# Shared-expert weight prefetch moved from the start of the mixing block to its last chunks, with small tidying of the stage code

A Trainium2 kernel in raw Bass, reviewed for correctness before it was run.

## The reference

~~~python
import numpy as np
import jax
import jax.numpy as jnp
def _softmax(x, axis=-1):
    return jax.nn.softmax(x, axis=axis)
def _gelu(x):
    return jax.nn.gelu(x, approximate=True)
def _silu(x):
    return jax.nn.silu(x)
def _sigmoid(x):
    return jax.nn.sigmoid(x)
def _layernorm(x, axis=-1, eps=1e-05):
    m = jnp.mean(x, axis=axis, keepdims=True)
    v = jnp.var(x, axis=axis, keepdims=True)
    return (x - m) / jnp.sqrt(v + eps)
def _scatter_add(tgt, idx, src, axis=0):
    return tgt.at[idx].add(src)
def _segment_sum(src, seg, n):
    return jax.ops.segment_sum(src, seg, n)
kernel_name = 'mk_flamingo_gated_d1_seqx_r2_fcca64'
def setup_inputs(seed: int=0):
    np.random.seed(seed)
    _w = jnp.asarray
    def _rec_inputs():
        import jax
        import jax.numpy as jnp
        _rk = jax.random.key(seed)
        x = -0.0002928 + 1 * jax.random.normal(jax.random.fold_in(_rk, 1), (8, 512, 1024), jnp.float32)
        _lenS = 512 - jax.random.randint(jax.random.fold_in(_rk, 7), (8,), 0, max(1, 512 // 4) + 1, jnp.int32)
        _lenS2 = 512 - jax.random.randint(jax.random.fold_in(_rk, 8), (8,), 0, max(1, 512 // 4) + 1, jnp.int32)
        _ctx_2048P = jax.random.normal(jax.random.fold_in(_rk, 11), (8, 16, 1024), jnp.float32)
        _ctx_2048c = jax.random.dirichlet(jax.random.fold_in(_rk, 511), 0.3 * jnp.ones((16,), jnp.float32), (8, 512))
        _ctx_2048t = jnp.einsum('bsk,bkd->bsd', _ctx_2048c, _ctx_2048P)
        _ctx_2048t = _ctx_2048t * jax.lax.rsqrt(jnp.mean(jnp.square(_ctx_2048t)) + 1e-12) * 0.953939
        ctx_2048 = -1.39393e-06 + 0.999914 * (_ctx_2048t + 0.3 * jax.random.normal(jax.random.fold_in(_rk, 611), (8, 512, 1024), jnp.float32))
        _g = jax.random.normal(jax.random.fold_in(_rk, 9001), (2, 1), jnp.float32)
        _g = jnp.sign(_g) * jnp.maximum(jnp.abs(_g), 1.0) + (_g == 0) * 1.0
        g_xattn = _g[0]
        g_ffn = _g[1]
        return (x, ctx_2048, g_xattn, g_ffn)
    x, ctx_2048, g_xattn, g_ffn = _rec_inputs()
    def _L0_xattn_setup():
        import jax, jax.numpy as jnp
        import numpy as np
        B, S, E, NH = (2, 512, 1024, 16)
        DH = E // NH
        EPS = 1e-06
        def _mlstm_forward(q, k, v, Wi, bi, Wf, bf, ln_scale):
            b, s, e = q.shape
            nh = Wi.shape[1]
            dh = e // nh
            x = jnp.concatenate([q, k, v], axis=-1)
            ig = (x @ Wi + bi).transpose(0, 2, 1)[..., None]
            fg = (x @ Wf + bf).transpose(0, 2, 1)[..., None]
            split = lambda t: t.reshape(b, s, nh, dh).transpose(0, 2, 1, 3)
            qh, kh, vh = (split(q), split(k), split(v))
            log_f = jax.nn.log_sigmoid(fg)
            log_f_cum = jnp.concatenate([jnp.zeros((b, nh, 1, 1), q.dtype), jnp.cumsum(log_f, axis=2)], axis=2)
            fg_mat = log_f_cum - jnp.transpose(log_f_cum, (0, 1, 3, 2))
            ltr = jnp.tril(jnp.ones((s, s), dtype=bool))
            log_fg = jnp.where(ltr, fg_mat[:, :, 1:, 1:], -jnp.inf)
            log_D = log_fg + jnp.transpose(ig, (0, 1, 3, 2))
            max_log_D = jnp.max(log_D, axis=-1, keepdims=True)
            D = jnp.exp(log_D - max_log_D)
            qk = jnp.einsum('bhsd,bhtd->bhst', qh, kh) / jnp.sqrt(jnp.asarray(dh, q.dtype))
            C = qk * D
            normalizer = jnp.maximum(jnp.abs(C.sum(-1, keepdims=True)), jnp.exp(-max_log_D))
            Cn = C / (normalizer + EPS)
            h = jnp.einsum('bhst,bhtd->bhsd', Cn, vh)
            mu = h.mean(-1, keepdims=True)
            var = ((h - mu) ** 2).mean(-1, keepdims=True)
            hn = (h - mu) * jax.lax.rsqrt(var + EPS)
            hn = hn * ln_scale.reshape(1, nh, 1, dh)
            return hn.transpose(0, 2, 1, 3).reshape(b, s, e)
        key = jax.random.key(seed)
        ks = jax.random.split(key, 6)
        q = jax.random.normal(ks[0], (B, S, E), dtype=jnp.float32)
        k = jax.random.normal(ks[1], (B, S, E), dtype=jnp.float32)
        v = jax.random.normal(ks[2], (B, S, E), dtype=jnp.float32)
        Wi = jax.random.normal(ks[3], (3 * E, NH), dtype=jnp.float32) * 0.02
        bi = jax.random.normal(ks[4], (NH,), dtype=jnp.float32) * 0.1
        Wf = jax.random.normal(ks[5], (3 * E, NH), dtype=jnp.float32) * 0.02
        bf = jnp.linspace(3.0, 6.0, NH, dtype=jnp.float32)
        ln_scale = jnp.ones((E,), dtype=jnp.float32)
        return {'q': q, 'k': k, 'v': v, 'Wi': Wi, 'bi': bi, 'Wf': Wf, 'bf': bf, 'ln_scale': ln_scale}
    _L0_xattn_all = _L0_xattn_setup()
    _L0_xattn_in = {k: v for k, v in _L0_xattn_all.items() if k in ('Wi', 'bi', 'Wf', 'bf', 'ln_scale')}
    del _L0_xattn_all
    def _L0_ffn_setup():
        import jax, jax.numpy as jnp
        import numpy as np
        B, S, D = (2, 1024, 1024)
        E, TOP_K = (16, 2)
        F_EXP, F_SH = (512, 1024)
        def _reference_tuple_inner(hidden_states, router_w, gate_w, up_w, down_w, shared_gate_w, shared_up_w, shared_down_w):
            b, s, d = hidden_states.shape
            flat = hidden_states.reshape(-1, d)
            T = flat.shape[0]
            router_logits = flat @ router_w.T
            probs = jax.nn.softmax(router_logits, axis=-1)
            topk_w, topk_idx = jax.lax.top_k(probs, TOP_K)
            topk_w = topk_w / jnp.sum(topk_w, axis=-1, keepdims=True)
            shared = jax.nn.silu(flat @ shared_gate_w) * (flat @ shared_up_w) @ shared_down_w
            flat_idx = topk_idx.reshape(-1)
            flat_w = topk_w.reshape(-1)
            token_ids = jnp.repeat(jnp.arange(T), TOP_K)
            order = jnp.argsort(flat_idx)
            sorted_tok = token_ids[order]
            sorted_w = flat_w[order]
            group_sizes = jnp.bincount(flat_idx, length=E).astype(jnp.int32)
            xs = flat[sorted_tok]
            g = jax.lax.ragged_dot(xs, gate_w, group_sizes)
            u = jax.lax.ragged_dot(xs, up_w, group_sizes)
            h = jax.nn.silu(g) * u
            dn = jax.lax.ragged_dot(h, down_w, group_sizes)
            routed = jnp.zeros_like(flat).at[sorted_tok].add(sorted_w[:, None] * dn)
            output = (shared + routed).reshape(b, s, d)
            return (output, router_logits)
        key = jax.random.key(seed)
        ks = jax.random.split(key, 8)
        scale = 0.02
        return {'hidden_states': jax.random.normal(ks[0], (B, S, D), jnp.float32), 'router_w': jax.random.normal(ks[1], (E, D), jnp.float32) * scale, 'gate_w': jax.random.normal(ks[2], (E, D, F_EXP), jnp.float32) * scale, 'up_w': jax.random.normal(ks[3], (E, D, F_EXP), jnp.float32) * scale, 'down_w': jax.random.normal(ks[4], (E, F_EXP, D), jnp.float32) * scale, 'shared_gate_w': jax.random.normal(ks[5], (D, F_SH), jnp.float32) * scale, 'shared_up_w': jax.random.normal(ks[6], (D, F_SH), jnp.float32) * scale, 'shared_down_w': jax.random.normal(ks[7], (F_SH, D), jnp.float32) * scale}
    _L0_ffn_all = _L0_ffn_setup()
    _L0_ffn_in = {k: v for k, v in _L0_ffn_all.items() if k in ('router_w', 'gate_w', 'up_w', 'down_w', 'shared_gate_w', 'shared_up_w', 'shared_down_w')}
    del _L0_ffn_all
    return {'x': x, 'ctx_2048': ctx_2048, 'g_xattn': g_xattn, 'g_ffn': g_ffn, 'L0_xattn_Wi': _L0_xattn_in['Wi'], 'L0_xattn_bi': _L0_xattn_in['bi'], 'L0_xattn_Wf': _L0_xattn_in['Wf'], 'L0_xattn_bf': _L0_xattn_in['bf'], 'L0_xattn_ln_scale': _L0_xattn_in['ln_scale'], 'L0_ffn_router_w': _L0_ffn_in['router_w'], 'L0_ffn_gate_w': _L0_ffn_in['gate_w'], 'L0_ffn_up_w': _L0_ffn_in['up_w'], 'L0_ffn_down_w': _L0_ffn_in['down_w'], 'L0_ffn_shared_gate_w': _L0_ffn_in['shared_gate_w'], 'L0_ffn_shared_up_w': _L0_ffn_in['shared_up_w'], 'L0_ffn_shared_down_w': _L0_ffn_in['shared_down_w']}
def reference(x, ctx_2048, g_xattn, g_ffn, L0_xattn_Wi, L0_xattn_bi, L0_xattn_Wf, L0_xattn_bf, L0_xattn_ln_scale, L0_ffn_router_w, L0_ffn_gate_w, L0_ffn_up_w, L0_ffn_down_w, L0_ffn_shared_gate_w, L0_ffn_shared_up_w, L0_ffn_shared_down_w):
    import jax
    import jax.numpy as jnp
    def _L0_xattn_ref(q, k, v, Wi, bi, Wf, bf, ln_scale):
        import jax, jax.numpy as jnp
        import numpy as np
        B, S, E, NH = (2, 512, 1024, 16)
        DH = E // NH
        EPS = 1e-06
        def _mlstm_forward(q, k, v, Wi, bi, Wf, bf, ln_scale):
            b, s, e = q.shape
            nh = Wi.shape[1]
            dh = e // nh
            x = jnp.concatenate([q, k, v], axis=-1)
            ig = (x @ Wi + bi).transpose(0, 2, 1)[..., None]
            fg = (x @ Wf + bf).transpose(0, 2, 1)[..., None]
            split = lambda t: t.reshape(b, s, nh, dh).transpose(0, 2, 1, 3)
            qh, kh, vh = (split(q), split(k), split(v))
            log_f = jax.nn.log_sigmoid(fg)
            log_f_cum = jnp.concatenate([jnp.zeros((b, nh, 1, 1), q.dtype), jnp.cumsum(log_f, axis=2)], axis=2)
            fg_mat = log_f_cum - jnp.transpose(log_f_cum, (0, 1, 3, 2))
            ltr = jnp.tril(jnp.ones((s, s), dtype=bool))
            log_fg = jnp.where(ltr, fg_mat[:, :, 1:, 1:], -jnp.inf)
            log_D = log_fg + jnp.transpose(ig, (0, 1, 3, 2))
            max_log_D = jnp.max(log_D, axis=-1, keepdims=True)
            D = jnp.exp(log_D - max_log_D)
            qk = jnp.einsum('bhsd,bhtd->bhst', qh, kh) / jnp.sqrt(jnp.asarray(dh, q.dtype))
            C = qk * D
            normalizer = jnp.maximum(jnp.abs(C.sum(-1, keepdims=True)), jnp.exp(-max_log_D))
            Cn = C / (normalizer + EPS)
            h = jnp.einsum('bhst,bhtd->bhsd', Cn, vh)
            mu = h.mean(-1, keepdims=True)
            var = ((h - mu) ** 2).mean(-1, keepdims=True)
            hn = (h - mu) * jax.lax.rsqrt(var + EPS)
            hn = hn * ln_scale.reshape(1, nh, 1, dh)
            return hn.transpose(0, 2, 1, 3).reshape(b, s, e)
        return _mlstm_forward(q, k, v, Wi, bi, Wf, bf, ln_scale)
    def _L0_ffn_ref(hidden_states, router_w, gate_w, up_w, down_w, shared_gate_w, shared_up_w, shared_down_w):
        import jax, jax.numpy as jnp
        import numpy as np
        B, S, D = (2, 1024, 1024)
        E, TOP_K = (16, 2)
        F_EXP, F_SH = (512, 1024)
        def _reference_tuple_inner(hidden_states, router_w, gate_w, up_w, down_w, shared_gate_w, shared_up_w, shared_down_w):
            b, s, d = hidden_states.shape
            flat = hidden_states.reshape(-1, d)
            T = flat.shape[0]
            router_logits = flat @ router_w.T
            probs = jax.nn.softmax(router_logits, axis=-1)
            topk_w, topk_idx = jax.lax.top_k(probs, TOP_K)
            topk_w = topk_w / jnp.sum(topk_w, axis=-1, keepdims=True)
            shared = jax.nn.silu(flat @ shared_gate_w) * (flat @ shared_up_w) @ shared_down_w
            flat_idx = topk_idx.reshape(-1)
            flat_w = topk_w.reshape(-1)
            token_ids = jnp.repeat(jnp.arange(T), TOP_K)
            order = jnp.argsort(flat_idx)
            sorted_tok = token_ids[order]
            sorted_w = flat_w[order]
            group_sizes = jnp.bincount(flat_idx, length=E).astype(jnp.int32)
            xs = flat[sorted_tok]
            g = jax.lax.ragged_dot(xs, gate_w, group_sizes)
            u = jax.lax.ragged_dot(xs, up_w, group_sizes)
            h = jax.nn.silu(g) * u
            dn = jax.lax.ragged_dot(h, down_w, group_sizes)
            routed = jnp.zeros_like(flat).at[sorted_tok].add(sorted_w[:, None] * dn)
            output = (shared + routed).reshape(b, s, d)
            return (output, router_logits)
        return _reference_tuple_inner(hidden_states, router_w, gate_w, up_w, down_w, shared_gate_w, shared_up_w, shared_down_w)[0]
    x = x + jnp.tanh(g_xattn[0]) * _L0_xattn_ref(_layernorm(x, axis=-1), ctx_2048, ctx_2048, L0_xattn_Wi, L0_xattn_bi, L0_xattn_Wf, L0_xattn_bf, L0_xattn_ln_scale)
    x = x + jnp.tanh(g_ffn[0]) * _L0_ffn_ref(_layernorm(x, axis=-1), L0_ffn_router_w, L0_ffn_gate_w, L0_ffn_up_w, L0_ffn_down_w, L0_ffn_shared_gate_w, L0_ffn_shared_up_w, L0_ffn_shared_down_w)
    return x
_drawn_inputs = setup_inputs
def setup_inputs(seed=0):
    import zlib
    import numpy as np
    out = dict(_drawn_inputs(seed))
    spreads = {'L0_xattn_ln_scale': (1.0, 0.2)}
    factors = {'L0_xattn_bi': 64.0}
    for name, (base, spread) in spreads.items():
        noise = np.random.default_rng([zlib.crc32(name.encode()), seed]).standard_normal(out[name].shape)
        drawn = base * np.exp(spread * noise) if base else spread * noise
        out[name] = jnp.asarray(drawn.astype(out[name].dtype))
    for name, factor in factors.items():
        out[name] = (out[name] * factor).astype(out[name].dtype)
    return out
~~~

## The kernel before

This version passed the check below.

Parts that the change does not touch are left out, as marked.

~~~python
from contextlib import ExitStack
import numpy as np
import concourse.bass as bass
from concourse import mybir
from concourse.alu_op_type import AluOpType as ALU
P = 128
B, S, D = 8, 512, 1024
T = B * S
NH, DH = 16, 64
NE, FE, FS = 16, 512, 1024
KD = D // P
NCH = T // P
CPB = S // P
HV = DH + 1
HG = 4
NG = NH // HG
LN_EPS, H_EPS = 1e-5, 1e-6
MIN_TILES = 2
MAX_TILES = 2 * T // P + MIN_TILES * NE + 2
CAP = T
PIECES = 12
GUP = 8
NEG = -3.0e38
DVE_PER_BATCH = 146
def ge(eng, sem, n):
    if isinstance(n, int) and n <= 0:
        return
    eng.wait_ge(sem, n)
def ge_apart(eng, past, *waits):
    for sem, n in waits:
        ge(eng, sem, n)
    eng.sem_inc(past, 1)
class Chain:
    def __init__(self, eng, sem):
        self.eng, self.sem, self.base, self.n = eng, sem, 0, 0
    def step(self, ins):
        ins.then_inc(self.sem, 1)
        self.n += 1
    def settle(self):
        self.eng.wait_ge(self.sem, self.base + self.n)
    def settle_apart(self, past):
        ge_apart(self.eng, past, (self.sem, self.base + self.n))
    def link(self, ins):
        self.step(ins)
        self.settle()
def mix_block(nc, t, keep):
    f32, f32r, i32, u32 = mybir.dt.float32, mybir.dt.float32r, mybir.dt.int32, mybir.dt.uint32
    ACT, AX = mybir.ActivationFunctionType, mybir.AxisListType
    with ExitStack() as ctx:
        def sb(name, shape, dt=f32):
            return ctx.enter_context(nc.sbuf_tensor(name, shape, dt))
        def pb(name, shape, dt=f32):
            return ctx.enter_context(nc.psum_tensor(name, shape, dt))
        def sem(name):
            return ctx.enter_context(nc.semaphore(name))
# ... lines 56 to 138 left out
        lg_ps, hot_rdy, rank_ps, pos_rdy = sem("lg_ps"), sem("hot_rdy"), sem("rank_ps"), sem("pos_rdy")
        top_rdy, ew_rdy = sem("top_rdy"), sem("ew_rdy")
        x_rows = t["x"].rearrange("(c p) d -> c p d", p=P)
        ctx_rows = t["ctx"].rearrange("(c p) (h d) -> c p h d", p=P, h=NH)
        x1_rows = t["x1"].rearrange("(c p) d -> c p d", p=P)
        xn_rows = t["xn"].rearrange("(c p) d -> c p d", p=P)
        TURN = ("A1", "B0", "D1", "B1", "A3", "E1", "B2", "A4", "B3", "A5", "E2",
                "A6", "C1", "A7", "E3", "B4", "A8", "L1", "Q1", "A9", "C2", "E4")
        OFFSET = {"L": 2, "Q": 2, "A": 1, "B": 0, "C": -1, "D": -2, "E": -2}
        def schedule(eng, chain, stages, fori):
            def turn(b, j):
                for stage, part in TURN:
                    at = j + OFFSET[stage]
                    where = (b + at // CPB, at % CPB) if at // CPB else (b, at)
                    if isinstance(where[0], int) and not 0 <= where[0] < B:
                        continue
                    if stage in stages:
                        stages[stage](int(part), *where)
            first = [("L", 1, 0), ("Q", 1, 0)] + [("A", part, 0) for part in range(1, 10)] + [("L", 1, 1), ("Q", 1, 1)]
            for stage, part, j in first:
                if stage in stages:
                    stages[stage](part, 0, j)
            for j in range(CPB):
                turn(0, j)
            before = chain.n if chain else 0
            with fori(1, B - 1) as b:
                if chain:
                    chain.base = (b - 1) * chain.per
                for j in range(CPB):
                    turn(b, j)
                if chain:
                    assert chain.n - before == chain.per, (chain.n - before, chain.per)
            if chain:
                chain.base = (B - 3) * chain.per
            for j in range(CPB + 2):
                turn(B - 1, j)
        def heads(g):
            return [8 * (g // 2) + g % 2 + 2 * n for n in range(HG)]
# ... lines 177 to 200 left out
        def _(sp):
            def load_x(b, j):
                c = b * CPB + j
                ge(sp, x1_rdy, c - 3)
                sp.dma_start(x[:, j, :], x_rows[c]).then_inc(x_in[j], 16)
                ge(sp, u_ps, NG * (c - 3))
                sp.dma_start(ctx_t[:, j], t["ctx_t"][c]).then_inc(ct_in[j], 16)
            def load_v(b, j):
# ... lines 209 to 211 left out
                sp.dma_start(ctx_v[:, j % 2, :, 0:DH], ctx_rows[c]).then_inc(cv_in[j % 2], 16)
            def stage_a(part, b, j):
                c = b * CPB + j
                if part == 1:
                    if isinstance(c, int) and c == 0:
                        load_x(0, 0)
                        load_x(0, 1)
                    load_v(b, j)
                    nb, nj = (b, j + 1) if j + 1 < CPB else (b + 1, 0)
                    if not (isinstance(nb, int) and nb >= B) and not (isinstance(c, int) and c == 0):
                        load_x(nb, nj)
                if part == 4:
                    ge(sp, neg_g_rdy, c + 1)
                    sp.dma_start(t["g_row"], neg_g[:, :]).then_inc(g_out, 16)
                    sp.wait_ge(g_out, 16 * c + 16)
                    ge(sp, d_rdy, NH * c)
                    sp.dma_start(gb[:, :, :], t["g_row"].rearrange("h s -> (h s)").partition_broadcast(P)
                                 ).then_inc(gb_in, 16)
            def stage_e(part, b, j):
                c = b * CPB + j
                if part == 1:
                    ge(sp, x1_rdy, c + 1)
                    sp.dma_start(x1_rows[c], x1[:, j % 2, :]).then_inc(x1_out[j % 2], 16)
                if part == 2:
                    ge(sp, xn_rdy, c + 1)
                    sp.dma_start(xn_rows[c], xn[:, j % 2, :]).then_inc(xn_out[j % 2], 16)
            sp.dma_start(w_gate[:, :, :], t["w_gate"].rearrange("(k p) n -> p k n", p=P)).then_inc(const_in, 16)
            sp.dma_start(gate_bias[:, :], t["gate_bias"].partition_broadcast(P)).then_inc(const_in, 16)
            sp.dma_start(rw[:, :, :], t["rw"].rearrange("(k p) n -> p k n", p=P)).then_inc(const_in, 16)
            sp.dma_start(lns[:, :], t["ln_scale"].partition_broadcast(P)).then_inc(const_in, 16)
            sp.dma_start(gx[:, 0:1], t["g_xattn"].partition_broadcast(P)).then_inc(const_in, 16)
            sp.dma_start(gx[:, 1:2], t["g_ffn"].partition_broadcast(P)).then_inc(const_in, 16)
            weights_in(sp, keep, expert_weights(t, NE, 0), slice(0, 3), stage_in)
            sp.wait_ge(pool_set, 1)
            sp.dma_start(t["lists"].rearrange("(p n) o -> p (n o)", p=P), zero_i[:, :]).then_inc(table_in, 16)
            schedule(sp, None, {"A": stage_a, "E": stage_e}, sp.Fori)
            for done in stage_in:
                sp.wait_ge(done, 16)
            for n in range(2):
                sp.wait_ge(x1_out[n], 16 * NCH // 2)
                sp.wait_ge(xn_out[n], 16 * NCH // 2)
        @block.gpsimd
        def _(pool):
            nc.gpsimd.memset(zero_i[:, :], 0).then_inc(pool_set, 1)
            nc.gpsimd.memset(ident[:, :], 0.0).then_inc(pool_set, 1)
            nc.gpsimd.memset(upper[:, :], 1.0).then_inc(pool_set, 1)
            nc.gpsimd.memset(headmask[:, :], 1.0).then_inc(pool_set, 1)
            nc.gpsimd.memset(mhalf[:, :], -0.5).then_inc(pool_set, 1)
            pool.wait_ge(pool_set, 5)
            nc.gpsimd.affine_select(out=ident[:, :], in_=ident[:, :], compare_op=ALU.not_equal, fill=1.0,
                                    base=0, pattern=[[-1, P]], channel_multiplier=1).then_inc(pool_set, 1)
            nc.gpsimd.affine_select(out=upper[:, :], in_=upper[:, :], compare_op=ALU.is_gt, fill=0.0,
                                    base=0, pattern=[[1, P]], channel_multiplier=-1).then_inc(pool_set, 1)
            nc.gpsimd.affine_select(out=headmask[:, :], in_=headmask[:, :], compare_op=ALU.is_ge, fill=0.0,
                                    base=0, pattern=[[-2, KD]], channel_multiplier=1).then_inc(pool_set, 1)
            pool.wait_ge(pool_set, 8)
            nc.gpsimd.affine_select(out=headmask[:, :], in_=headmask[:, :], compare_op=ALU.is_ge, fill=0.0,
                                    base=1, pattern=[[2, KD]], channel_multiplier=-1).then_inc(pool_set, 1)
            nc.gpsimd.iota(tok_all[:, :], pattern=[[P, NCH]], base=0, channel_multiplier=1).then_inc(pool_set, 1)
            nc.gpsimd.iota(iota_e[:, :], pattern=[[1, NE]], base=0, channel_multiplier=0,
                           allow_small_or_imprecise_dtypes=True).then_inc(pool_set, 1)
            pool.wait_ge(table_in, 16)
            def stage_l(part, b, j):
                c = b * CPB + j
                ge(pool, var1, c + 1)
                nc.gpsimd.tensor_tensor(rs1[:, 1:2], rs1[:, 0:1], mhalf[:, 0:1], ALU.pow).then_inc(rs1_rdy, 1)
            def stage_a(part, b, j):
                c = b * CPB + j
                if part == 7:
# ... lines 281 to 284 left out
                if part == 8 and j < CPB - 1:
# ... lines 286 to 288 left out
                    nc.gpsimd.tensor_tensor(ks[:, :, :], ctx_v[:, j % 2, :, 0:DH],
                                            cols[:, j, 1, :, None].to_broadcast([P, NH, DH]),
                                            ALU.mult).then_inc(ks_rdy, 1)
            def stage_c(part, b, j):
                c = b * CPB + j
                if part == 2:
                    ge(pool, var_rdy, c + 1)
                    nc.gpsimd.tensor_tensor(var[:, 2, :], var[:, 1, :], mhalf[:, :], ALU.pow).then_inc(hrs_rdy, 1)
            def stage_d(part, b, j):
                c = b * CPB + j
                if part == 1:
                    ge(pool, o_rdy, c + 1)
                    o = sq[:, :, :].rearrange("p h d -> p (h d)")
                    nc.gpsimd.tensor_tensor(o, o, lns[:, :], ALU.mult).then_inc(scaled_rdy, 1)
            def stage_e(part, b, j):
                c = b * CPB + j
                if part == 1:
# ... lines 306 to 314 left out
            schedule(pool, None, {"L": stage_l, "A": stage_a, "C": stage_c, "D": stage_d, "E": stage_e}, pool.Fori)
            pool.wait_ge(scat0, 16 * NCH)
            pool.wait_ge(scat1, 16 * NCH)
        @block.scalar
        def _(act):
# ... lines 320 to 322 left out
            nc.scalar.activation(lns[:, :], lns[:, :], ACT.Copy, scale=gx[:, 0:1]).then_inc(act_set, 1)
            nc.scalar.activation(keep["tgf"][:, :], gx[:, 1:2], ACT.Copy).then_inc(act_set, 1)
            def turned(before, n, dst):
                act.wait_ge(tr_ps, before + n + 1)
                nc.scalar.activation(dst, p_tr[n][:, :, :], ACT.Copy).then_inc(tr_sb, 1)
            def stage_q(part, b, j):
                c = b * CPB + j
                if part == 1:
                    for n in range(2):
                        if n == 0:
                            ge(act, u_ps, NG * (c - 1))
                        turned(turn_count("q", b, j), n, q_t[:, j % 2, 4 * n:4 * n + 4, :])
            def stage_a(part, b, j):
                c = b * CPB + j
                if part == 3:
# ... lines 338 to 341 left out
                if part == 5:
# ... lines 343 to 347 left out
                    if 0 < j < CPB - 1:
                        act.wait_ge(rows_rdy, c + 1)
                        nc.scalar.activation(dec[:, 1:2], dec[:, 0:1], ACT.Exp).then_inc(dec_rdy, 1)
                if part == 9:
                    ge(act, gb_rdy, c + 1)
# ... lines 353 to 357 left out
                if part == 8 and j > 0:
                    for n in range(2):
                        if n == 0:
                            ge(act, u_ps, NG * c)
                        turned(turn_count("qs", b, j), n, qs_t[:, 4 * n:4 * n + 4, :])
            def stage_b(part, b, j):
                c = b * CPB + j
                if part > 0:
# ... lines 366 to 368 left out
                    nc.scalar.activation(uc[:, j % 2, heads(g)[0]:heads(g)[-1] + 1:2, :],
                                         p_u[g % 2][:, 0:HG * HV].rearrange("p (h d) -> p h d", d=HV),
                                         ACT.Copy).then_inc(u_rdy, 1)
            def stage_c(part, b, j):
                c = b * CPB + j
                if part == 1:
                    act.wait_ge(cen_rdy, c + 1)
                    nc.scalar.activation(sq[:, :, :], uc[:, j % 2, :, 0:DH], ACT.Square).then_inc(sq_rdy, 1)
            def stage_e(part, b, j):
                c = b * CPB + j
                if part == 2:
# ... lines 380 to 387 left out
        def _(dve):
# ... lines 389 to 393 left out
            nc.vector.memset(zero_row[:, :], 0.0).then_inc(dve_set, 1)
            nc.vector.memset(hot_acc[:, :], 0.0).then_inc(dve_set, 1)
            for n in range(2):
                nc.vector.memset(ctx_v[:, n, :, DH:HV], 1.0).then_inc(dve_set, 1)
            dve.wait_ge(pool_set, 11)
            idv = ident[0:NH, 0:NH].rearrange("p (j o) -> p o j", o=2)
            nc.vector.tensor_reduce(out=headsel[:, 0:1], in_=idv[:, 0, :], axis=AX.X, op=ALU.add).then_inc(dve_set, 1)
            nc.vector.tensor_reduce(out=headsel[:, DH:DH + 1], in_=idv[:, 1, :], axis=AX.X, op=ALU.add).then_inc(dve_set, 1)
            dve.wait_ge(dve_set, 8)
            for o in (0, DH):
                nc.vector.tensor_copy(headsel[:, o + 1:o + DH], headsel[:, o:o + 1].to_broadcast([NH, DH - 1])
                                      ).then_inc(dve_set, 1)
            dve.wait_ge(const_in, 96)
            nc.vector.tensor_tensor(w_gate[:, KD:2 * KD, :], w_gate[:, KD:2 * KD, :], w_gate[:, 2 * KD:3 * KD, :],
                                    ALU.add).then_inc(dve_set, 1)
            dve.wait_ge(dve_set, 11)
            def stage_l(part, b, j):
                c = b * CPB + j
                if True:
                    dve.wait_ge(x_in[j], 16 * b + 16)
                    step(nc.vector.bn_stats(st1[:, 0, :], x[:, j, 0:512]))
                    step(nc.vector.bn_stats(st1[:, 1, :], x[:, j, 512:1024]))
                    chain.settle_apart(past)
                    link(nc.vector.bn_aggr(mv1[:, :], st1[:, :, :].rearrange("p a b -> p (a b)")))
                    nc.vector.tensor_scalar(rs1[:, 0:1], mv1[:, 1:2], LN_EPS, None, ALU.add).then_inc(var1, 1)
            def stage_q(part, b, j):
                c = b * CPB + j
                if part == 1:
                    dve.wait_ge(rs1_rdy, c + 1)
                    ge(dve, gates_ps, c)
                    ge(dve, qs_rdy, (CPB - 1) * b + max(j - 1, 0))
                    nc.vector.tensor_scalar(q[:, :, :].rearrange("p h d -> p (h d)"), x[:, j, :], mv1[:, 0:1], rs1[:, 1:2],
                                            ALU.subtract, ALU.mult).then_inc(q_rdy, 1)
            def stage_a(part, b, j):
                c = b * CPB + j
                if part == 3:
                    dve.wait_ge(gates_ps, c + 1)
                    link(nc.vector.tensor_tensor(gates[:, :], p_gate[:, 0:2 * NH], gate_bias[:, :], ALU.add))
                    f = gates[:, NH:2 * NH]
                    nc.vector.scalar_tensor_tensor(out=absf[:, :], in0=f, scalar=-1.0, in1=f, op0=ALU.mult,
                                                   op1=ALU.max).then_inc(absf_rdy, 1)
                if part == 4:
                    f = gates[:, NH:2 * NH]
# ... lines 437 to 444 left out
                    g0 = NEG if j == 0 else gmax[:, was, P - 1:P]
                    link(nc.vector.tensor_tensor_scan(fcum[:, now, :], one_row[:, :], p_row[0:NH, P:2 * P], f0,
                                                      ALU.mult, ALU.add))
                    link(nc.vector.tensor_tensor(rows[:, 0, :], p_row[0:NH, 0:P], fcum[:, now, :], ALU.subtract))
                    link(nc.vector.tensor_tensor_scan(gmax[:, now, :], zero_row[:, :], rows[:, 0, :], g0,
                                                      ALU.add, ALU.max))
                    ge(dve, g_out, 16 * c)
                    nc.vector.tensor_scalar(neg_g[:, :], gmax[:, now, :], -1.0, None, ALU.mult).then_inc(neg_g_rdy, 1)
                    step(nc.vector.tensor_scalar(rows[:, 1, :], rows[:, 0, :], gmax[:, now, P - 1:P], None, ALU.subtract))
                    if 0 < j < CPB - 1:
                        step(nc.vector.tensor_tensor(dec[:, 0:1], gmax[:, was, P - 1:P], gmax[:, now, P - 1:P], ALU.subtract))
                    if j > 0:
                        dve.wait_ge(neg_g_rdy, c + 1)
                        step(nc.vector.tensor_scalar(rows[:, 3, :], neg_g[:, :], gmax[:, was, P - 1:P], None, ALU.add))
                    nc.vector.scalar_tensor_tensor(out=rows[:, 2, :], in0=fcum[:, now, :], scalar=-1.0,
                                                   in1=gmax[:, now, :], op0=ALU.mult, op1=ALU.subtract
                                                   ).then_inc(rows_rdy, 1)
                if part == 6 and 0 < j < CPB - 1:
                    if True:
                        n = (CPB - 2) * b + j
                        dve.wait_ge(dec_rdy, n)
                        ge(dve, dec_ps, n - 1)
                        nc.vector.tensor_scalar(decm[:, :], headmask[:, :], dec[:, 1:2], None, ALU.mult).then_inc(decm_rdy, 1)
                if part == 8 and j > 0:
                    dve.wait_ge(cols_rdy, 2 * c + 2)
                    link(nc.vector.tensor_scalar(qfac[:, :], cols[:, j, 3, :], DH ** -0.5, None, ALU.mult))
                    nc.vector.tensor_tensor(qs[:, :, :], q[:, :, :], qfac[:, :, None].to_broadcast([P, NH, DH]),
                                            ALU.mult).then_inc(qs_rdy, 1)
            def stage_b(part, b, j):
                c = b * CPB + j
                if part < NG:
                    g = part
                    dve.wait_ge(d_rdy, NH * c + HG * (g + 1))
                    dve.wait_ge(sc_ps, NG * c + g + 1)
                    ge(dve, u_ps, NG * c + g - 1)
                    nc.vector.scalar_tensor_tensor(
                        out=cmat[:, g % 2, :, :], in0=p_sc[:, :, :],
                        scalar=DH ** -0.5, in1=dmat[:, j % 2, heads(g)[0]:heads(g)[-1] + 1:2, :],
                        op0=ALU.mult, op1=ALU.mult).then_inc(c_rdy, 1)
                if part == 4 and j < CPB - 1:
                    n = (CPB - 1) * b + j
                    if j > 0:
                        dve.wait_ge(dec_ps, (CPB - 2) * b + j)
                        dve.wait_ge(u_ps, NG * c + NG)
                        link(nc.vector.tensor_tensor(state[:, :, :], state[:, :, :],
                                                     p_gate[:, 64 + 64 * (j % 2):64 + 64 * (j % 2) + KD, None].to_broadcast([P, KD, HV]), ALU.mult))
                    for m in range(2):
# ... lines 492 to 497 left out
                        ins.then_inc(state_rdy, 1)
            def stage_c(part, b, j):
                c = b * CPB + j
                u = uc[:, j % 2, :, 0:DH]
# ... lines 502 to 515 left out
                if part == 2:
                    dve.wait_ge(sq_rdy, c + 1)
                    link(nc.vector.tensor_reduce(out=var[:, 0, :], in_=sq[:, :, :], axis=AX.X, op=ALU.add))
                    nc.vector.tensor_scalar(var[:, 1, :], var[:, 0, :], 1.0 / DH, H_EPS, ALU.mult, ALU.add
                                            ).then_inc(var_rdy, 1)
            def stage_d(part, b, j):
                c = b * CPB + j
                u = uc[:, j % 2, :, 0:DH]
                if part == 1:
                    dve.wait_ge(hrs_rdy, c + 1)
                    nc.vector.tensor_tensor(sq[:, :, :], u, var[:, 2, :, None].to_broadcast([P, NH, DH]), ALU.mult
                                            ).then_inc(o_rdy, 1)
            def stage_e(part, b, j):
                c = b * CPB + j
                if part == 1:
                    dve.wait_ge(scaled_rdy, c + 1)
                    ge(dve, x1_out[j % 2], 16 * (2 * b + j // 2))
                    nc.vector.tensor_tensor(x1[:, j % 2, :], x[:, j, :], sq[:, :, :].rearrange("p h d -> p (h d)"),
                                            ALU.add).then_inc(x1_rdy, 1)
                    dve.wait_ge(x1_rdy, c + 1)
                    step(nc.vector.bn_stats(st2[:, 0, :], x1[:, j % 2, 0:512]))
                    step(nc.vector.bn_stats(st2[:, 1, :], x1[:, j % 2, 512:1024]))
                    chain.settle_apart(past)
                    link(nc.vector.bn_aggr(mv2[:, :], st2[:, :, :].rearrange("p a b -> p (a b)")))
                    nc.vector.tensor_scalar(rs2[:, 0:1], mv2[:, 1:2], LN_EPS, None, ALU.add).then_inc(var2, 1)
                if part == 2:
                    dve.wait_ge(rs2_rdy, c + 1)
                    ge(dve, xn_out[j % 2], 16 * (2 * b + j // 2))
                    nc.vector.tensor_scalar(xn[:, j % 2, :], x1[:, j % 2, :], mv2[:, 0:1], rs2[:, 1:2],
                                            ALU.subtract, ALU.mult).then_inc(xn_rdy, 1)
                if part == 3:
                    dve.wait_ge(lg_ps, c + 1)
# ... lines 548 to 558 left out
                    settle()
                    nc.vector.tensor_tensor(hot[:, 2, :], hot[:, 0, :], hot[:, 1, :], ALU.add).then_inc(hot_rdy, 1)
                if part == 4:
                    dve.wait_ge(rank_ps, c + 1)
                    for k in range(2):
                        step(nc.vector.scalar_tensor_tensor(out=scr[:, k, :], in0=p_rt[:, 32:32 + NE], scalar=1.0,
                                                            in1=hot[:, k, :], op0=ALU.mult, op1=ALU.mult))
                    step(nc.vector.tensor_tensor(hot_acc[:, :], hot_acc[:, :], hot[:, 2, :], ALU.add))
                    settle()
                    link(nc.vector.tensor_reduce(out=rank[:, bass.ds(2 * c, 2)], in_=scr[:, :, :], axis=AX.X, op=ALU.add))
                    ge(dve, scat0, 16 * (c - 1))
                    ge(dve, scat1, 16 * (c - 1))
                    step(nc.vector.tensor_copy(tok[:, j % 2:j % 2 + 1], tok_all[:, bass.ds(c, 1)]))
                    nc.vector.scalar_tensor_tensor(out=posi[:, j % 2, :], in0=posf[:, :], scalar=float(CAP),
                                                   in1=rank[:, bass.ds(2 * c, 2)], op0=ALU.mult, op1=ALU.add
                                                   ).then_inc(pos_rdy, 1)
                    dve.wait_ge(ew_rdy, c + 1)
                    link(nc.vector.tensor_scalar(ew[:, 2:3], ew[:, 1:2], 1.0, None, ALU.add))
                    link(nc.vector.reciprocal(wts[:, bass.ds(2 * c, 1)], ew[:, 2:3]))
                    step(nc.vector.tensor_scalar(wts[:, bass.ds(2 * c + 1, 1)], ew[:, 1:2], wts[:, bass.ds(2 * c, 1)], None, ALU.mult))
            schedule(dve, chain, {"L": stage_l, "Q": stage_q, "A": stage_a, "B": stage_b, "C": stage_c, "D": stage_d, "E": stage_e}, dve.Fori)
            settle()
            dve.wait_ge(rank_ps, NCH)
            dve.wait_ge(hot_rdy, NCH)
        @block.tensor
        def _(pe):
            pe.wait_ge(pool_set, 11)
            pe.wait_ge(dve_set, 11)
            pe.wait_ge(const_in, 96)
            def turn_tile(src, dst):
                for k in range(4):
                    last = nc.tensor.transpose(p_tr[dst][:, k, :], src[:, k * P:(k + 1) * P], ident[:, :])
                last.then_inc(tr_ps, 1)
            def p_tr_free(kind, b, j):
                ge(pe, tr_sb, turn_count(kind, b, j))
            def stage_q(part, b, j):
                c = b * CPB + j
                if part == 1:
                    pe.wait_ge(q_rdy, c + 1)
# ... lines 598 to 601 left out
            def stage_a(part, b, j):
# ... lines 603 to 608 left out
                    for k in range(2 * KD):
                        lhs = q_t[:, j % 2, k, :] if k < KD else ctx_t[:, j, k - KD, :]
                        last = nc.tensor.matmul(p_gate[:, 0:2 * NH], lhs, w_gate[:, k, :], start=(k == 0),
                                                stop=(k == 2 * KD - 1))
                    last.then_inc(gates_ps, 1)
                if part == 4:
                    pe.wait_ge(lf_rdy, c + 1)
                    ge(pe, cols_rdy, 2 * c)
                    for m in range(2):
                        last = nc.tensor.transpose(p_row[0:NH, m * P:(m + 1) * P], gates[:, m * NH:(m + 1) * NH], ident[:, :])
                    last.then_inc(gt_ps, 1)
                if part == 5:
                    ge_apart(pe, past, (rows_rdy, c + 1))
                    which = [r for r in range(4) if not (r == 1 and j == CPB - 1) and not (r == 3 and j == 0)]
                    for r in which:
                        last = nc.tensor.transpose(p_row[:, 256 + r * NH:256 + (r + 1) * NH], rows[:, r, :], ident[0:NH, 0:NH])
                    last.then_inc(cols_ps, 1)
                if part == 6 and 0 < j < CPB - 1:
                    if True:
                        pe.wait_ge(decm_rdy, (CPB - 2) * b + j)
                        nc.tensor.matmul(p_gate[:, 64 + 64 * (j % 2):64 + 64 * (j % 2) + KD], headsel[:, :], decm[:, :], start=True, stop=True
                                         ).then_inc(dec_ps, 1)
                if part == 8 and j > 0:
                    pe.wait_ge(qs_rdy, (CPB - 1) * b + j)
                    p_tr_free("qs", b, j)
                    flat = qs[:, :, :].rearrange("p h d -> p (h d)")
                    for n in range(2):
                        turn_tile(flat[:, 512 * n:512 * n + 512], n)
            def scores(b, j, g):
                c = b * CPB + j
                ge(pe, c_rdy, NG * c + g)
                for n, h in enumerate(heads(g)):
                    lo = DH * (h % 2)
                    last = nc.tensor.matmul(p_sc[:, n, :], ctx_t[lo:lo + DH, j, h // 2, :],
                                            q_t[lo:lo + DH, j % 2, h // 2, :], start=True, stop=True)
                last.then_inc(sc_ps, 1)
            def values(b, j, g):
                c = b * CPB + j
                pe.wait_ge(c_rdy, NG * c + g + 1)
                ge(pe, u_rdy, NG * c + g - 1)
# ... lines 649 to 658 left out
            def states_done(b, j):
                return (CPB - 1) * b + j
            def stage_b(part, b, j):
                c = b * CPB + j
                if part == 0:
# ... lines 664 to 676 left out
                if part == 4:
                    values(b, j, 3)
                    if j < CPB - 1:
                        pe.wait_ge(ks_rdy, states_done(b, j) + 1)
                        for m in range(2):
# ... lines 682 to 687 left out
                            last.then_inc(ds_ps, 1)
            def stage_e(part, b, j):
                c = b * CPB + j
                if part == 2:
# ... lines 692 to 707 left out
            schedule(pe, None, {"Q": stage_q, "A": stage_a, "B": stage_b, "E": stage_e}, pe.Fori)
def expert_weights(t, e, shared_half=0):
    if isinstance(e, int) and e == NE:
        part = slice(shared_half * FE, (shared_half + 1) * FE)
        return t["sg"][:, part], t["su"][:, part], t["sd"][part, :]
    return tuple(t[n][bass.ds(e, 1)].rearrange("o a b -> (o a) b") for n in ("eg", "eu", "ed"))
def weights_in(eng, keep, matrices, which, done):
    stage = keep["stage"]
    places = (stage[:, 0:GUP, 0:FE], stage[:, 0:GUP, FE:D], stage[:, GUP:PIECES, :])
    for place, matrix, sem in zip(places[which], matrices[which], done):
        eng.dma_start(place, matrix.rearrange("(k p) f -> p k f", p=P)).then_inc(sem, 16)
def ffn_block(nc, t, keep, routed):
    f32, f32r, i32 = mybir.dt.float32, mybir.dt.float32r, mybir.dt.int32
    ACT, AX = mybir.ActivationFunctionType, mybir.AxisListType
    with ExitStack() as ctx:
        tag = "b" if routed else "a"
        def sb(name, shape, dt=f32):
            return ctx.enter_context(nc.sbuf_tensor(f"{name}_{tag}", shape, dt))
        def sem(name):
            return ctx.enter_context(nc.semaphore(f"{name}_{tag}"))
# ... lines 728 to 737 left out
        p_x = [ctx.enter_context(nc.psum_tensor(f"p_x{n}_{tag}", [P, 4, P], f32)) for n in range(2)]
        p_g = ctx.enter_context(nc.psum_tensor(f"p_g_{tag}", [P, FE], f32))
        p_up = ctx.enter_context(nc.psum_tensor(f"p_up_{tag}", [P, FE], f32))
        p_h = ctx.enter_context(nc.psum_tensor(f"p_h_{tag}", [P, FE // P, P], f32))
        p_y = [ctx.enter_context(nc.psum_tensor(f"p_y{n}_{tag}", [P, 512], f32)) for n in range(2)]
# ... lines 743 to 804 left out
        def _(sp):
# ... lines 806 to 858 left out
            store_joined(NCH)
            sp.wait_ge(z_out, 16 * NCH)
            if not routed:
                for done in (wg_in, wu_in, wd_in):
                    sp.wait_ge(done, 16)
        @block.gpsimd
        def _(pool):
            def rows_of(i, e, c, first):
                if c is None:
                    part = e * (CAP // P)
# ... lines 869 to 876 left out
                if c is None:
                    nc.gpsimd.indirect_dma_start(
                        out=xg[:, :], out_offset=None, in_=t["xn"],
                        in_offset=bass.IndirectOffsetOnAxis(ap=idx[:, :], axis=0)).then_inc(x_in, 16)
                else:
                    pool.dma_start(xg[:, :], xn_rows[c]).then_inc(x_in, 16)
            first_tile = [0]
            list_parts = t["lists"].rearrange("(n p) w -> n p w", p=P)
            def body(i, q, e, c, first, prev, last):
                if first:
                    first_tile[0] = i
# ... lines 888 to 911 left out
        def _(act):
            def split_gu(i, e):
# ... lines 914 to 916 left out
                for p in range(GUP):
                    nc.scalar.activation(w_hi[:, p, :], stage[:, p, :], ACT.Copy).then_inc(gu_hi, 1)
            def split_d(i, e, prev):
                ge(act, wd_in, 16 * e)
                if prev:
                    act.wait_ge(y_ps, 2 * i)
                for p in range(GUP, PIECES):
                    nc.scalar.activation(w_hi[:, p, :], stage[:, p, :], ACT.Copy).then_inc(d_hi, 1)
            def h_high(i):
                act.wait_ge(ht_ps, i)
# ... lines 927 to 935 left out
            def y_right(q):
                act.wait_ge(y_ps, 2 * q)
                nc.scalar.activation(y[:, 512:D], p_y[1][:, :], ACT.Copy).then_inc(y_rdy, 1)
            def body(i, q, e, c, first, prev, last):
                if first:
                    split_gu(i, e)
# ... lines 942 to 959 left out
        def _(dve):
# ... lines 961 to 982 left out
            def product(i):
                dve.wait_ge(g_rdy, i + 1)
                nc.vector.tensor_tensor(h[:, :], g[:, :], p_up[:, :], ALU.mult).then_inc(gu_free, 1)
            def silu(i):
                dve.wait_ge(exp_rdy, i + 1)
                nc.vector.tensor_scalar(eg[:, :], eg[:, :], 1.0, None, ALU.add).then_inc(silu_step, 1)
                dve.wait_ge(silu_step, 2 * i + 1)
                nc.vector.reciprocal(eg[:, :], eg[:, :]).then_inc(silu_step, 1)
                dve.wait_ge(silu_step, 2 * i + 2)
                nc.vector.tensor_tensor(h[:, :], h[:, :], eg[:, :], ALU.mult).then_inc(h_rdy, 1)
            def join(q, c):
                k = c - 1
                dve.wait_ge(base_in, 16 * c)
                if routed:
# ... lines 997 to 1001 left out
                    nc.vector.scalar_tensor_tensor(out=r0[:, :], in0=r1[:, :], scalar=keep["wts"][:, bass.ds(2 * k + 1, 1)],
                                                   in1=r0[:, :], op0=ALU.mult, op1=ALU.add).then_inc(join_step, 1)
                    dve.wait_ge(join_step, 4 * k + 2)
                    if isinstance(c, int) and c == 1:
                        dve.wait_ge(y_out, 16 * q)
                ge(dve, z_out, 16 * k)
                for n in range(2):
# ... lines 1009 to 1011 left out
                    if routed:
                        nc.vector.tensor_tensor(r0[:, half], p_y[n][:, :], r0[:, half], ALU.add).then_inc(join_step, 1)
                        dve.wait_ge(join_step, 4 * k + n + 3)
                        src = r0[:, half]
# ... lines 1016 to 1018 left out
            def tables():
# ... lines 1020 to 1043 left out
                link(nc.vector.tensor_reduce(out=slot_f[:, :], in_=hot[:, :, :], axis=AX.X, op=ALU.add))
                nc.vector.tensor_tensor(slot_i[:, :], slot_f[:, :], keep["rank"][:, :], ALU.add).then_inc(slots_rdy, 1)
            def body(i, q, e, c, first, prev, last):
                if first:
                    split_gu(i, e)
# ... lines 1049 to 1066 left out
        def _(pe):
            trio = ((xt_hi, w_hi), (xt_lo, w_hi), (xt_hi, w_lo))
            def turn_x(i, c):
                if c is None or isinstance(c, int) and c == 0:
                    pe.wait_ge(x_in, 16 * i + 16)
                else:
                    pe.wait_ge(xs_in, 16 * c)
# ... lines 1074 to 1081 left out
            def down(i, e):
                pe.wait_ge(ht_rdy, i)
                for n in range(2):
# ... lines 1085 to 1091 left out
                    last.then_inc(y_ps, 1)
            def body(i, q, e, c, first, prev, last):
                ge(pe, gu_free, i)
                ge(pe, exp_rdy, i)
# ... lines 1096 to 1118 left out
def build(nc, t):
    f32 = mybir.dt.float32
    with ExitStack() as ctx:
        shapes = {"stage": [P, PIECES, D], "ident": [P, P], "iota_e": [P, NE], "hot_acc": [P, NE], "tgf": [P, 1],
                  "eidx": [P, 2 * NCH], "rank": [P, 2 * NCH], "wts": [P, 2 * NCH]}
        keep = {n: ctx.enter_context(nc.sbuf_tensor(n, s, f32)) for n, s in shapes.items()}
# ... lines 1125 to 1127 left out
def kernel(**inputs):
# ... lines 1129 to 1154 left out
    for name, value in given.items():
        value = _np.ascontiguousarray(value)
        arrays[f"in_{name}"] = value
        t[name] = nc.dram_tensor(f"in_{name}", value.shape, _mybir.dt.from_np(value.dtype), kind="ExternalInput").ap()
    for name, shape, dt in (("x1", (T, D), f32), ("xn", (T, D), f32), ("z", (T, D), f32), ("g_row", (NH, P), f32),
                            ("lists", (NE * CAP + P, 1), i32), ("y", (MAX_TILES * P, D), f32)):
        t[name] = nc.dram_tensor(f"mid_{name}", shape, dt, kind="Internal").ap()
    out = nc.dram_tensor("out_0", (T, D), f32, kind="ExternalOutput").ap()
# ... lines 1163 to 1167 left out
~~~

## The change

The three shared-expert matrices that the following feed-forward block needs were loaded at the very start of the mixing block, ahead of work that is urgent there. The change issues them one at a time on the sync queue in the last three chunks of the A stage, each behind that chunk's gate broadcast. They still arrive before the block ends, and the first activations no longer queue behind them. The rest removes `if True:` wrappers, renames a list in `schedule` and wraps a long line, with the instruction streams meant to stay the same.

~~~diff
--- before.py
+++ after.py
@@ -153,10 +153,10 @@
                     if isinstance(where[0], int) and not 0 <= where[0] < B:
                         continue
                     if stage in stages:
                         stages[stage](int(part), *where)
-            first = [("L", 1, 0), ("Q", 1, 0)] + [("A", part, 0) for part in range(1, 10)] + [("L", 1, 1), ("Q", 1, 1)]
-            for stage, part, j in first:
+            ahead = [("A", part, 0) for part in range(1, 10)]
+            for stage, part, j in [("L", 1, 0), ("Q", 1, 0)] + ahead + [("L", 1, 1), ("Q", 1, 1)]:
                 if stage in stages:
                     stages[stage](part, 0, j)
             for j in range(CPB):
                 turn(0, j)
@@ -226,8 +226,11 @@
                     sp.wait_ge(g_out, 16 * c + 16)
                     ge(sp, d_rdy, NH * c)
                     sp.dma_start(gb[:, :, :], t["g_row"].rearrange("h s -> (h s)").partition_broadcast(P)
                                  ).then_inc(gb_in, 16)
+                    if isinstance(c, int) and c >= NCH - 3:
+                        n = c - (NCH - 3)
+                        weights_in(sp, keep, expert_weights(t, NE, 0), slice(n, n + 1), stage_in[n:n + 1])
             def stage_e(part, b, j):
                 c = b * CPB + j
                 if part == 1:
                     ge(sp, x1_rdy, c + 1)
@@ -240,9 +243,8 @@
             sp.dma_start(rw[:, :, :], t["rw"].rearrange("(k p) n -> p k n", p=P)).then_inc(const_in, 16)
             sp.dma_start(lns[:, :], t["ln_scale"].partition_broadcast(P)).then_inc(const_in, 16)
             sp.dma_start(gx[:, 0:1], t["g_xattn"].partition_broadcast(P)).then_inc(const_in, 16)
             sp.dma_start(gx[:, 1:2], t["g_ffn"].partition_broadcast(P)).then_inc(const_in, 16)
-            weights_in(sp, keep, expert_weights(t, NE, 0), slice(0, 3), stage_in)
             sp.wait_ge(pool_set, 1)
             sp.dma_start(t["lists"].rearrange("(p n) o -> p (n o)", p=P), zero_i[:, :]).then_inc(table_in, 16)
             schedule(sp, None, {"A": stage_a, "E": stage_e}, sp.Fori)
             for done in stage_in:
@@ -408,15 +410,14 @@
                                     ALU.add).then_inc(dve_set, 1)
             dve.wait_ge(dve_set, 11)
             def stage_l(part, b, j):
                 c = b * CPB + j
-                if True:
-                    dve.wait_ge(x_in[j], 16 * b + 16)
-                    step(nc.vector.bn_stats(st1[:, 0, :], x[:, j, 0:512]))
-                    step(nc.vector.bn_stats(st1[:, 1, :], x[:, j, 512:1024]))
-                    chain.settle_apart(past)
-                    link(nc.vector.bn_aggr(mv1[:, :], st1[:, :, :].rearrange("p a b -> p (a b)")))
-                    nc.vector.tensor_scalar(rs1[:, 0:1], mv1[:, 1:2], LN_EPS, None, ALU.add).then_inc(var1, 1)
+                dve.wait_ge(x_in[j], 16 * b + 16)
+                step(nc.vector.bn_stats(st1[:, 0, :], x[:, j, 0:512]))
+                step(nc.vector.bn_stats(st1[:, 1, :], x[:, j, 512:1024]))
+                chain.settle_apart(past)
+                link(nc.vector.bn_aggr(mv1[:, :], st1[:, :, :].rearrange("p a b -> p (a b)")))
+                nc.vector.tensor_scalar(rs1[:, 0:1], mv1[:, 1:2], LN_EPS, None, ALU.add).then_inc(var1, 1)
             def stage_q(part, b, j):
                 c = b * CPB + j
                 if part == 1:
                     dve.wait_ge(rs1_rdy, c + 1)
@@ -459,13 +460,12 @@
                     nc.vector.scalar_tensor_tensor(out=rows[:, 2, :], in0=fcum[:, now, :], scalar=-1.0,
                                                    in1=gmax[:, now, :], op0=ALU.mult, op1=ALU.subtract
                                                    ).then_inc(rows_rdy, 1)
                 if part == 6 and 0 < j < CPB - 1:
-                    if True:
-                        n = (CPB - 2) * b + j
-                        dve.wait_ge(dec_rdy, n)
-                        ge(dve, dec_ps, n - 1)
-                        nc.vector.tensor_scalar(decm[:, :], headmask[:, :], dec[:, 1:2], None, ALU.mult).then_inc(decm_rdy, 1)
+                    n = (CPB - 2) * b + j
+                    dve.wait_ge(dec_rdy, n)
+                    ge(dve, dec_ps, n - 1)
+                    nc.vector.tensor_scalar(decm[:, :], headmask[:, :], dec[:, 1:2], None, ALU.mult).then_inc(decm_rdy, 1)
                 if part == 8 and j > 0:
                     dve.wait_ge(cols_rdy, 2 * c + 2)
                     link(nc.vector.tensor_scalar(qfac[:, :], cols[:, j, 3, :], DH ** -0.5, None, ALU.mult))
                     nc.vector.tensor_tensor(qs[:, :, :], q[:, :, :], qfac[:, :, None].to_broadcast([P, NH, DH]),
@@ -575,9 +575,10 @@
                     dve.wait_ge(ew_rdy, c + 1)
                     link(nc.vector.tensor_scalar(ew[:, 2:3], ew[:, 1:2], 1.0, None, ALU.add))
                     link(nc.vector.reciprocal(wts[:, bass.ds(2 * c, 1)], ew[:, 2:3]))
                     step(nc.vector.tensor_scalar(wts[:, bass.ds(2 * c + 1, 1)], ew[:, 1:2], wts[:, bass.ds(2 * c, 1)], None, ALU.mult))
-            schedule(dve, chain, {"L": stage_l, "Q": stage_q, "A": stage_a, "B": stage_b, "C": stage_c, "D": stage_d, "E": stage_e}, dve.Fori)
+            schedule(dve, chain, {"L": stage_l, "Q": stage_q, "A": stage_a, "B": stage_b, "C": stage_c,
+                                  "D": stage_d, "E": stage_e}, dve.Fori)
             settle()
             dve.wait_ge(rank_ps, NCH)
             dve.wait_ge(hot_rdy, NCH)
         @block.tensor
@@ -623,12 +624,11 @@
                     for r in which:
                         last = nc.tensor.transpose(p_row[:, 256 + r * NH:256 + (r + 1) * NH], rows[:, r, :], ident[0:NH, 0:NH])
                     last.then_inc(cols_ps, 1)
                 if part == 6 and 0 < j < CPB - 1:
-                    if True:
-                        pe.wait_ge(decm_rdy, (CPB - 2) * b + j)
-                        nc.tensor.matmul(p_gate[:, 64 + 64 * (j % 2):64 + 64 * (j % 2) + KD], headsel[:, :], decm[:, :], start=True, stop=True
-                                         ).then_inc(dec_ps, 1)
+                    pe.wait_ge(decm_rdy, (CPB - 2) * b + j)
+                    nc.tensor.matmul(p_gate[:, 64 + 64 * (j % 2):64 + 64 * (j % 2) + KD], headsel[:, :], decm[:, :], start=True, stop=True
+                                     ).then_inc(dec_ps, 1)
                 if part == 8 and j > 0:
                     pe.wait_ge(qs_rdy, (CPB - 1) * b + j)
                     p_tr_free("qs", b, j)
                     flat = qs[:, :, :].rearrange("p h d -> p (h d)")
~~~

## The check

The check is the build for the chip, then a run in the instruction-level simulator with its race detector on. The run must end, and the outputs must be finite and agree with the reference within bounds. The ways it can end:

A. it passes
B. a data race: two accesses to the same memory (SBUF, PSUM or DRAM) that nothing orders, a PSUM bank conflict among them
C. a semaphore race: a wait that different increments can meet, or an increment or clear that is not ordered with a wait and can change what the wait sees
D. deadlock or hang: instructions wait on each other for ever, whether the build finds the cycle, the simulator stops, or the run times out
E. NaN or inf turns up in an output or on the way
F. wrong values: finite, but they differ from the reference by more than the check allows
G. a read of memory that was never written or still holds another tile's data, or an access out of bounds
H. the build refuses the kernel: no space, an operand or instruction that the hardware rules do not allow, or a check of the builder such as low-precision accumulation
I. the chip stops the program with an error

## The review, before the run

The only change to any instruction stream is where `weights_in` runs. That place deserves the least trust, because `for done in stage_in: sp.wait_ge(done, 16)` hangs if any one of the three loads is skipped.

**Does each load run exactly once?**
- NCH is 4096 / 128 = 32, so the guard is `isinstance(c, int) and c >= 29`. CPB is 4 and stage A has offset 1.
- In the tail, `turn(B - 1, j)` runs with b = 7 as a Python integer. For j = 0, 1, 2, `at` is 1, 2, 3, which gives c = 29, 30, 31. For j = 3, `at` is 4, `where` becomes (8, 0), and the bounds test skips it. For j = 4 and 5 it is again batch 8 and skipped.
- Chunk 28 is emitted by the loop body at `turn(b, 3)`, where c is a loop expression. The guard is false there and does not need to fire.
- The prologue's A part 4 has c = 0, and `turn(0, j)` reaches c = 1 to 4. All are integers below 29.
- `"A4"` appears once in TURN, so n takes 0, 1 and 2 once each. Nothing is emitted inside the loop body, so no load repeats per trip.

**Semaphore counts.** `slice(n, n + 1)` applied to `places` and `matrices`, zipped with `stage_in[n:n+1]`, gives one DMA and one +16 per semaphore. The final waits ask for 16 on each. The Trainium skill's "DMA: Bandwidth & Descriptors" page says only the full 16 means the data has landed, and the wait is for the full 16. No semaphore is shared between two of these loads. `const_in` still receives six increments, 96, matching the consumers' `wait_ge(const_in, 96)`.

**The `stage` buffer.** `keep["stage"]` is its own allocation in `build`. In the version that passed, it was filled at the start and had to survive to the end of this block, so nothing in the block can be using it as scratch. Writing it later therefore meets no other access here. The readers are in the feed-forward block, after SP has waited on all three semaphores. The sources `sg`, `su` and `sd` are external inputs that nothing writes.

**Deadlock through SP's order.** At part 4, SP waits on `neg_g_rdy`, `g_out` and `d_rdy`, issues the `gb` broadcast, and only then issues a weight load. The new call adds no wait, so SP cannot be blocked by it. Later x, ctx and x1 transfers may be slower, but their consumers wait on their own semaphores. No engine shown waits on `stage_in` early; parts of the other engines' preambles are not shown, which leaves a small risk.

**`g_row` and `gb` reuse.** The write, `sp.wait_ge(g_out, 16 * c + 16)`, `ge(sp, d_rdy, NH * c)` and the broadcast keep their order. The weight load touches neither buffer.

**Python scoping.** `n` becomes local to SP's `stage_a`, which reads no outer `n`. The outer `for n in range(2)` belongs to the enclosing function. `stage_in` was already iterated twice, so it is a reusable sequence, and a list or a tuple both slice.

**Tidying.** Removing `if True:` from `stage_l` and from the two part 6 branches keeps every statement under the same real condition. The step and link counts are unchanged, so the assertion against `chain.per` and `chain.base` still hold. The list built with `ahead` expands to the same 13 entries in the same order, and `first` has no other use in `schedule`.

**Shapes and numerics.** The access patterns of the three loads are the same as before, with whole-matrix destinations in disjoint parts of `stage`. All three parts are written: pieces 0 to 7 in both halves, and pieces 8 to 11. No arithmetic changes.

Chances: A 95%, B 1%, C 1%, D 1%, E 0.3%, F 0.5%, G 0.5%, H 0.5%, I 0.2%.

Forecast: A.

## The result

The version passed the check.

## Which parts matter

Each of these was run through the same check:

- the change without its part at lines 412 to 418 (from `if True:`) of the kernel before: passed the check
- the change without its part at lines 463 to 467 (from `if True:`) of the kernel before: passed the check
- the change without its part at lines 579 to 630 (from `schedule(dve, chain, {"L": stage_l, "Q": stage_q, "A": stage_a, "B": s`) of the kernel before: passed the check

## Why

The version passes because each of the three moved loads is still issued exactly once, and SP still waits for all three before it leaves the block.

**Issued once.** NCH is 32, so the guard `isinstance(c, int) and c >= NCH - 3` admits 29, 30 and 31. Stage A has offset 1 and CPB is 4. In the tail, `turn(B - 1, j)` has b = 7 as a plain integer, and j = 0, 1, 2 gives c = 29, 30, 31. At j = 3, 4 and 5 stage A falls in batch 8, and `not 0 <= where[0] < B` skips it.

Chunk 28 belongs to the loop: `fori(1, B - 1)` ends with b = 6, and j = 3 there maps to batch 7, chunk 0. In the loop c is not an integer, so the guard emits nothing.

Three loads therefore fit the tail exactly. A fourth load guarded by `c >= NCH - 4` would have fallen on chunk 28 and never been issued. Its semaphore would have stayed at zero, and the wait on it would never have been met. That variant was not run.

**Counted once.** `slice(n, n + 1)` cuts `places` and `matrices`, and `stage_in[n:n+1]` cuts the semaphores the same way, so the `zip` pairs load n with semaphore n. Passing the whole `stage_in` would have paired every load with the first semaphore. It would have reached 48 while the other two stayed at 0, and `sp.wait_ge(done, 16)` would have hung. Not run.

Deleting the old `weights_in(... slice(0, 3), stage_in)` matters for the count too. Had it stayed, each semaphore would have received 32 against a wait for 16. That wait alone would then not have shown that the second copy had landed. Not run.

**SP's own order.** The new DMA is placed after the `gb` broadcast and adds no wait. The waits ahead of it, on `neg_g_rdy`, `g_out` and `d_rdy`, are those of the earlier version, so no new cycle can form.

**The staging memory.** `keep["stage"]` is a separate allocation in `build`. The earlier version filled it first and passed, which is consistent with nothing else in the block writing it.

Among the lines shown, the final waits on `stage_in` are the only waits for these loads before the feed-forward block. In the feed-forward block `ge(act, wd_in, 16 * e)` asks for nothing at e = 0, because `ge` returns when n is a plain integer that is not positive. If the first pass starts at e = 0, the order of its first reads comes from the end of the mixing block. The lines that fix that starting value are left out.

**The tidying.** The run without the hunk at `if True:` in `stage_l`, the run without the one in DVE part 6, and the run without the part covering the wrapped `schedule` call and PE part 6 all passed. None of these edits is needed for the pass. The code agrees: the same statements run under the same real condition.

**Not settled.** No run shown separates the added loads from the deleted line or from the `ahead` rename. No timing is shown, so whether the early x loads start sooner is open.

## On a chip

A simulator pass does not show how the three late loads share time with the last x1 and xn stores: the Trainium skill's "DMA: Bandwidth & Descriptors" page says all issuing engines use the same 16 DMA engines. That page also says that only the full count of 16 means the data has landed, and the code waits for 16 on each of the three semaphores. No chip run is shown.

## The review in hindsight

The review forecast A, and the check passed. The step that decided it was counting the tail's turns: c = 29, 30, 31 as integers, chunk 28 left to the loop, and batch 8 skipped, so each semaphore gets one +16 against one wait for 16. It rightly picked that count as the place to distrust, since a skipped load would have hung SP.

Its judgement that the tidying was neutral agrees with the three runs that left out the `if True:` removals and the wrapped `schedule` call; no run left out the `ahead` rename.

One thin spot: it said the feed-forward readers come after SP's waits without noting that `ge(act, wd_in, 16 * e)` is empty at e = 0, which could leave the first reads to depend on the end of the mixing block. The conclusion was unaffected.

## What to carry to other kernels

When a load moves from straight-line code into a scheduled stage behind an `isinstance(c, int)` guard, list which chunks are emitted with integer indices that pass the whole guard, and check that there are exactly as many as there are loads and that each is emitted once. Then match each load to its own semaphore through any slice or `zip`, and check that the old call is gone. Keep a wait for the full 16 on each load before its readers, since the Trainium skill's "DMA: Bandwidth & Descriptors" page says a smaller count does not tell which bytes have landed.
